# A change to a kernel

A Trainium2 kernel in raw Bass. Each change is traced through the code before it is run; then its result is given, and at the end why.

## The inputs

The reference program's inputs, by name, type and shape:

~~~text
x: float32 [6250, 256]
src: int32 [100000]
dst: int32 [100000]
edge_attr_2: float32 [100000, 2]
edge_weight: float32 [100000]
L0_gnn_W: float32 [256, 8, 32]
L0_gnn_att_src: float32 [8, 32]
L0_gnn_att_dst: float32 [8, 32]
L0_gnn_bias: float32 [256]
L1_gnn_W1: float32 [256, 512]
L1_gnn_b1: float32 [512]
L1_gnn_gamma1: float32 [512]
L1_gnn_beta1: float32 [512]
L1_gnn_W2: float32 [512, 256]
L1_gnn_b2: float32 [256]
L1_gnn_gamma2: float32 [256]
L1_gnn_beta2: float32 [256]
L2_gnn_W: float32 [256, 256]
L2_gnn_b: float32 [256]
L3_gnn_W_forward: float32 [64, 256]
L3_gnn_W_reverse: float32 [64, 256]
L3_gnn_attn_forward: float32 [1, 4, 64]
~~~

## The kernel

This version passes the check below. Parts that the changes do not touch are left out, as marked.

~~~python
from contextlib import ExitStack
import numpy as np
import concourse.bass as bass
from concourse import mybir
F32 = mybir.dt.float32
I32 = mybir.dt.int32
ALU = mybir.AluOpType
ACT = mybir.ActivationFunctionType
AXX = mybir.AxisListType.X
P = 128
NODES = 6250
EDGES = 100000
FEAT = 256
# ... lines 14 to 19 left out
STEPS = CHUNKS + NODE_TILES - 1
GROUP = 16
GROUPS = -(-STEPS // GROUP)
LOT = 7
LOTS = NODE_TILES // LOT
STEPS_PAD = GROUPS * GROUP
# ... lines 26 to 34 left out
ROW0 = FEAT + HEADS0
# ... lines 36 to 67 left out
        self.up = (sem, by)
# ... lines 69 to 78 left out
    def at(self, name, k=0):
        return self(k * len(self.names) + self.names.index(name))
    def done(self, name):
        assert self.names[self.given % len(self.names)] == name, (name, self.given)
        self.given += 1
        return self.up
# ... lines 85 to 87 left out
    def take(self, n):
        span = Span(self.sem, self.given, n, self.by)
        self.given += n * self.by
        return span
# ... lines 92 to 98 left out
def bcast(ap, axis, shape):
    return ap.unsqueeze(axis).to_broadcast(shape)
# ... lines 101 to 106 left out
class Dense:
    def __init__(self, signals, source, k_chunks, weights, width, ring, turn_banks, banks, ident):
        turned, kept, product = signals
        self.turned, self.kept, self.product = (s.take(NODE_TILES) for s in (turned, kept, product))
        self.source, self.k_chunks, self.weights, self.width = source, k_chunks, weights, width
# ... lines 112 to 127 left out
    def multiply(self, e, j, taken):
# ... lines 129 to 131 left out
        for k in range(self.k_chunks):
            t = e.matmul(self.out(j), self.ring[:, j % 2, k * P:(k + 1) * P], self.weights[:, k, :],
# ... lines 134 to 197 left out
def build(nc, io):
    ctx = ExitStack()
    with ctx:
        def sb(name, width, dt=F32, rows=P):
            return ctx.enter_context(nc.sbuf_tensor(name, [rows, width], dt))
        def signal(name, by=1):
            return Signal(ctx.enter_context(nc.semaphore(name)), by)
        def dram(name, shape, dt=F32):
            return nc.dram_tensor(name, shape, dt, kind="Internal").ap()
        reg_x = sb("reg_x", max(NODE_TILES * FEAT, 3 * GROUP * (ROW0 + 1)))
# ... lines 208 to 228 left out
        psum = [ctx.enter_context(nc.psum_tensor(f"bank{k}", [P, 512], F32)) for k in range(8)]
        tab_h0 = dram("tab_h0", [NODES_PAD, ROW0])
        tab_x1 = dram("tab_x1", [NODES_PAD, FEAT])
        tab_xs = dram("tab_xs", [NODES_PAD, FEAT])
        tab_h2 = dram("tab_h2", [NODES_PAD, FEAT])
        tab_x2 = dram("tab_x2", [NODES_PAD, FEAT])
        tab_h3 = dram("tab_h3", [NODES_PAD, ROW3])
        slot_dram = dram("slot_dram", [STEP_BLOCKS * P, 1], I32)
        x_sb = reg_x[:, 0:NODE_TILES * FEAT].rearrange("p (t f) -> p t f", f=FEAT)
        acc = reg_acc[:, :].rearrange("p (t f) -> p t f", f=ACC_W)
        sums = acc[:, :, 0:FEAT]
        eps_col = small[:, 440:441]
        rings_a = reg_b[:, 6700:6840]
        cells_a, cells_b = Cells(adst[:, 0:80], 8), Cells(adst[:, 80:160], 8)
        degree, root_degree = adst[:, 160:160 + NODE_TILES], adst[:, 220:220 + NODE_TILES]
        recip = reg_b[:, 7000:7000 + NODE_TILES * HEADS0].rearrange("p (t h) -> p t h", h=HEADS0)
        s_load = signal("loads", 16)
        s_ends = signal("ends_loaded", 16)
        s_rowload = signal("rows_loaded", 16)
        s_store = signal("stores", 16)
        s_edge_rows, s_edge_more = signal("edge_rows_loaded", 16), signal("edge_values_loaded", 16)
        s_xtile = [signal(f"x_tile{k}_loaded", 16) for k in range(XTILES)]
        s_normed = [signal(f"x_tile{k}_stored", 16) for k in range(XTILES)]
        s_close = {n: signal(f"{n}_close") for n in ("vector", "scalar")}
        s_shift = signal("pair_shifted")
        s_lot = [signal(f"x_lot{k}_loaded", 16) for k in range(LOTS)]
        s_stage = [signal(f"stage{k}_stored", 16) for k in range(3)]
        s_slot = [signal(f"arrival{k}", 16) for k in range(ARRIVALS)]
        s_landed = [signal(f"pass{k}_landed") for k in (1, 2, 3, 4)]
        s_free = signal("slot_free")
        s_group = [signal(f"group{k}_gathered", 16) for k in range(3)]
        v_order, p_order, a_order, t_order = (
            signal(f"{n}_order") for n in ("vector", "gpsimd", "scalar", "tensor"))
        s_turned, s_turned2 = signal("tile_turned"), signal("hidden_turned")
        s_kept, s_kept2 = signal("tile_kept"), signal("hidden_kept")
        s_product, s_product2 = signal("dense_product"), signal("dense_product2")
        s_taken, s_taken2 = signal("product_taken"), signal("product2_taken")
        s_row_turned, s_row_kept = signal("edge_row_turned"), signal("edge_row_kept")
        norm_a = [signal(f"norm_{n}") for n in ("stats", "moments", "root", "inverse", "shift", "scaled")]
        norm_b = [signal(f"norm2_{n}") for n in ("stats", "moments", "root", "inverse", "shift", "scaled")]
        s_hot, s_edge, s_added = signal("hot_made"), signal("edge_product"), signal("product_added")
        s_weighted, s_scaled = signal("rows_weighted"), signal("sums_scaled")
        s_denscaled = signal("denominators_scaled")
        s_chain = {n: signal(f"{n}_chain") for n in ("vector", "tensor", "scalar")}
        s_far, s_hot4 = signal("distance_made"), signal("four_hots_made")
        s_mixed, s_reverse = signal("message_mixed"), signal("reverse_scaled")
        s_mean, s_bias, s_residual = signal("mean_made"), signal("bias_added"), signal("residual_added")
        s_degree, s_gamma, s_beta = signal("degree_scaled"), signal("gamma_scaled"), signal("beta_added")
        s_cleared, s_hidden = signal("sums_cleared"), signal("hidden_made")
        s_hid_in, s_hid_v = signal("hidden_root"), signal("hidden_normed")
        small_i = small[:, 0:P].bitcast(I32)
        part_i = small[:, P:P + 1].bitcast(I32)
        part = small[:, 130:131]
        group_i = small[:, 135:136].bitcast(I32)
        c_first, c_next, key = small[0:T, 444:445], small[0:T, 445:446], small[0:T, 448:449]
        up_and_next, cut_of, most_key, is_most = (small[0:T, a:b] for a, b in ((446, 448), (170, 172), (172, 173), (173, 174)))
        cut_at, turn_by = small[:, 174:176], small[:, 176:177]
        of_tile, place, ends_at, is_before, starts_at, group_of = (small[0:T, 180 + k:181 + k] for k in range(6))
        base_i = small[0:1, 186:187].bitcast(I32)
        tile_off_rank = small[0:T, 452:455]
        rank = tile_off_rank[:, 2:3]
        ranked_chunk, ranked_most = small[:, 456:456 + STEP_BLOCKS], small[:, 463:463 + STEP_BLOCKS]
        ranked_over, ranked_under = small[:, 470:470 + STEP_BLOCKS], small[:, 330:330 + STEP_BLOCKS]
        ranked_idx = small[:, 477:477 + STEP_BLOCKS].bitcast(I32)
        ranked_all = small[:, 484:484 + 3 * STEP_BLOCKS].rearrange("p (b k) -> p b k", k=3)
        ranked_node = small[:, 505:505 + STEP_BLOCKS]
        step_i = small[:, 144:144 + STEP_BLOCKS].bitcast(I32)
        step_no = small[:, 160:160 + STEP_BLOCKS]
        position = small[:, 340:340 + STEP_BLOCKS]
        ones_row = small[0:1, 200:200 + P]
        lap_i = small[:, 350:350 + STEP_BLOCKS].bitcast(I32)
        slot_of = small[:, 360:360 + STEP_BLOCKS]
        slot_i = small[:, 370:370 + STEP_BLOCKS].bitcast(I32)
        landed_of = small[:, 380:380 + STEP_BLOCKS]
        end_dst = reg_a[0:1, 800:800 + CHUNKS].bitcast(I32)
        end_tile = reg_a[0:1, 1600:1600 + CHUNKS].bitcast(I32)
        through_i = reg_a[0:1, 5700:5700 + POSITIONS].bitcast(I32)
        begun = reg_a[0:T, 3200:3200 + POSITIONS]
        adst_twice = reg_a[:, 4790:4790 + 2 * T * HEADS0]
        spare = scratch[:, 3 * GROUP * ROW3 + 7488 + STEPS_PAD:]
        WIDE = STEP_BLOCKS * P
        end_f = reg_a[0:1, 4000:4000 + CHUNKS]
        end_all = reg_a[0:T, 800:800 + CHUNKS]
        end_hits = reg_a[0:T, 1600:1600 + CHUNKS]
        key_diag, at_rank = (reg_a[0:T, 2400 + 50 * k:2400 + 50 * k + T] for k in range(2))
        ones_wide = reg_b[0:T, 3 * STEP_BLOCKS * P:3 * STEP_BLOCKS * P + P]
# ... lines 315 to 329 left out
        head_starts = reg_b[0:1, 4 * STEPS_PAD:4 * STEPS_PAD + GROUPS]
        carried = reg_b[:, 4 * STEPS_PAD + 64:4 * STEPS_PAD + 64 + GROUPS]
        counts = reg_acc[:, 0:2 * STEPS_PAD]
        ones_col = reg_acc[:, 2 * STEPS_PAD:2 * STEPS_PAD + 1]
        goes_on = reg_acc[0:1, 2000:2000 + GROUPS]
        going = reg_acc[0:1, 2100:2100 + GROUPS]
# ... lines 336 to 338 left out
        stage = [at[:, 0:LOT * ROW0].rearrange("p (t f) -> p t f", f=ROW0)
                 for at in (reg_b[:, 3520:], reg_b[:, 3520 + LOT * ROW0:], spare)]
        pre_p = p_order.named("iota part step line rest_clear")
        pre_v = v_order.named(
            "iota_row part ident step_no ones_row end_tile end_f ones_wide line prod_src w_src prod_dst w_dst "
# ... lines 344 to 379 left out
        def prep_gpsimd(e):
            e.iota(small_i, pattern=[[1, P]], base=0, channel_multiplier=0).then_inc(*pre_p.done("iota"))
            e.iota(part_i, pattern=[[0, 1]], base=0, channel_multiplier=1).then_inc(*pre_p.done("part"))
# ... lines 383 to 413 left out
        def prep_tensor(e):
# ... lines 415 to 419 left out
            for i in range(FLAGS + 7):
# ... lines 421 to 440 left out
                if i == 18:
# ... lines 442 to 444 left out
                    e.matmul(psum[7][0:1, 0:T], part[0:T, :], at_rank, start=True, stop=True)
# ... lines 446 to 467 left out
                if i == FLAGS + 6:
                    e.wait_ge(*pre_v.at("going_less"))
                    e.matmul(psum[4][:, 0:GROUPS], ones_row, going, start=True,
# ... lines 471 to 479 left out
        def step_flags(e, i):
# ... lines 481 to 512 left out
            if i == FLAGS + 6:
# ... lines 514 to 523 left out
                e.tensor_scalar(carried, psum[4][:, 0:GROUPS], part, None,
                                ALU.is_equal).then_inc(*pre_v.done("carried"))
        def score_weights(e, att_row, where, name):
            e.tensor_tensor(prod0, w0[:, :, 0:FEAT], bcast(att_row, 1, [P, 2, FEAT]),
# ... lines 528 to 531 left out
        def ranks(e, i):
# ... lines 533 to 537 left out
            if i == 3:
                e.wait_ge(*pre_v.at("ends"))
                e.tensor_scalar(end_hits, end_all, part[0:T, :], 0.0, ALU.is_lt, ALU.add,
# ... lines 541 to 543 left out
            if i == 4:
                e.wait_ge(*pre_v.at("first"))
                e.tensor_scalar(end_hits, end_all, part[0:T, :], 0.0, ALU.is_le, ALU.add,
# ... lines 547 to 554 left out
                e.scalar_tensor_tensor(out=key, in0=part[0:T, :], scalar=float(64 * T - 64 * RANKED + 1), in1=most_key,
                                       op0=ALU.mult, op1=ALU.add).then_inc(*pre_v.done("key"))
                e.scalar_tensor_tensor(out=up_and_next[:, 0:1], in0=c_next, scalar=2.0, in1=part[0:T, :], op0=ALU.add,
                                       op1=ALU.add)
                e.tensor_scalar(up_and_next[:, 1:2], part[0:T, :], 1.0, None,
# ... lines 560 to 569 left out
            if i == 6:
                e.wait_ge(*pre_t.at("cuts"))
                e.tensor_copy(cut_at, psum[7][:, 0:2]).then_inc(*pre_v.done("cut_at"))
                e.scalar_tensor_tensor(out=place, in0=c_first, scalar=1.0, in1=part[0:T, :], op0=ALU.add,
                                       op1=ALU.add).then_inc(*pre_v.done("place_part"))
                e.wait_ge(*pre_v.at("cut_at"))
                e.tensor_tensor(is_before, part[0:T, :], cut_at[0:T, 1:2], ALU.is_lt).then_inc(*pre_v.done("is_before"))
                e.tensor_tensor(rank, part[0:T, :], cut_at[0:T, 1:2], ALU.subtract).then_inc(*pre_v.done("rank_less"))
# ... lines 578 to 585 left out
                e.tensor_copy(tile_off_rank[:, 0:1], part[0:T, :]).then_inc(*pre_v.done("tile_off_a"))
# ... lines 587 to 668 left out
        def prep_vector(e):
            e.wait_ge(*pre_p.at("iota"))
            e.tensor_copy(iota_row[:, :], small_i).then_inc(*pre_v.done("iota_row"))
            e.wait_ge(*pre_p.at("part"))
            e.tensor_copy(part, part_i).then_inc(*pre_v.done("part"))
            e.wait_ge(*pre_v.at("part"))
            e.tensor_scalar(ident[:, :], iota_row[:, :], part, None, ALU.is_equal).then_inc(*pre_v.done("ident"))
# ... lines 676 to 689 left out
            for i in range(FLAGS + 7):
                if inside(i - 4, NODE_TILES):
# ... lines 692 to 695 left out
                    e.tensor_copy(stage[a % 3][:, j % LOT, :], dense0.out(j)[:, 0:ROW0])
                    e.tensor_copy(adst_twice.rearrange("p (k t h) -> p k t h", k=2, h=HEADS0)[:, :, j, :],
                                  bcast(dense0.out(j)[:, ROW0:ACC_W], 1, [P, 2, HEADS0])).then_inc(*h_taken.up)
# ... lines 699 to 724 left out
            e.wait_ge(*pre_t.at("carried"))
            e.wait_ge(*pre_rows.end)
            e.wait_ge(*src_loaded.end)
            for k in range(3):
                e.wait_ge(*stored[k].end)
        rank_regs = {}
        def load_ranks(e, name, t0):
            if name not in rank_regs:
                rank_regs[name] = [e.alloc_register(f"rank{k}") for k in range(2 * GROUP)]
            a = t0 % (2 * GROUP)
            e.load(rank_regs[name][a:a + GROUP], rank_row[0:1, t0:t0 + GROUP])
        slot_regs = {}
        def load_slots(e, name, t0):
            if name not in slot_regs:
                slot_regs[name] = ([e.alloc_register(f"slot{k}") for k in range(GROUP)],
                                   [e.alloc_register(f"part{k}") for k in range(2)])
            n = min(GROUP, STEPS_PAD - t0)
            e.load(slot_regs[name][0][0:n], slot_row[:, t0:t0 + n])
        def slot_rows(e, name, t, a, b):
            words, parts = slot_regs[name]
            e.reg_alu(parts[0], words[t % GROUP], PLACE_BITS, op=ALU.logical_shift_right)
            v = e.snap(parts[0], min_val=0, max_val=(SLOTS - 1) * FEAT)
            return scratch[:, bass.DynSlice(v + a if a else v, b - a)]
        def chunks_needed(e, name, t):
            words, parts = slot_regs[name]
            e.reg_alu(parts[1], words[t % GROUP], PLACES - 1, op=ALU.bitwise_and)
            return e.snap(parts[1], min_val=1, max_val=POSITIONS)
        end_regs = []
        def load_ends(e, c0, n):
            if not end_regs:
                end_regs.extend(e.alloc_register(f"end{k}") for k in range(ENDS_AT_ONCE + 1))
            e.load(end_regs[0:n], ends_row[0:1, c0:c0 + n])
        def steps_through(e, c):
            e.reg_alu(end_regs[ENDS_AT_ONCE], end_regs[c % ENDS_AT_ONCE], PLACES - 1, op=ALU.bitwise_and)
            return e.snap(end_regs[ENDS_AT_ONCE], min_val=1, max_val=STEPS)
        def rank_value(e, name, t):
            return e.snap(rank_regs[name][t % (2 * GROUP)], min_val=0, max_val=NODE_TILES - 1)
        def sums_of(e, i, a, b):
# ... lines 763 to 769 stand in the diff
        at_b = [4 * STEPS_PAD + 128]
        def cut(width, rows=P):
            at_b[0] += width
            return reg_b[0:rows, at_b[0] - width:at_b[0]]
        upright, turned3 = cut(3 * P), cut(3 * P)
        first, second = cut(2 * P), cut(2 * P)
        dst_part = cut(P)
        both = cut(2 * P)
        begin_col = cut(2)
        node_both = cut(2 * H)
        shrink0 = cut(H)
        step_masks, tails, states, begins = (cut(2 * P, rows=1) for _ in range(4))
        assert at_b[0] <= 7488
        level = small[0:1, 400:400 + 4 * H].rearrange("p (k f) -> p k f", k=2)
        bank_t, bank_3, bank_d, bank_c = (psum[4], psum[5]), psum[6][:, 0:3 * P], psum[6][:, 3 * P:4 * P], psum[7]
        h0_v = v_order.named("level begins ones clear src_less src_below src_at")
        h0_p = p_order.named("src_idx")
        src_below = reg_w[:, 1280:1280 + POSITIONS]
        bias0_load = s_load.take(1)
        bias0 = reg_w[:, 0:FEAT]
        x_tiles = reg_w[:, FEAT:(1 + XTILES) * FEAT].rearrange("p (s f) -> p s f", f=FEAT)
        c_stats, c_recip, c_moments = small[:, 0:6], small[:, 8:8 + HEADS0], (small[:, 16:18], small[:, 18:20])
        c_in, c_roots, c_inverse, c_off = small[:, 20:24], small[:, 24:28], small[:, 28:32], small[:, 32:34]
        x_tile = [s_xtile[k].take(len(range(k, T, XTILES))) for k in range(XTILES)]
        normed = [s_normed[k].take(len(range(k, T, XTILES))) for k in range(XTILES)]
        cl_v = s_close["vector"].named("den degree recip mean biased residual stats moments variance", T)
        cl_s = s_shift.named("inverse shift0 shift1", T // 2 + 1)
        cl_a = s_close["scalar"].named("roots scaled0 degree0 scaled1 degree1", T // 2 + 1)
        x1_stored = s_store.take(T)
        def closing(i):
            return [(k, i - LAST_OF_RANK[k] - LAG0 + 1) for k in range(T) if inside(i - LAST_OF_RANK[k] - LAG0, 8)]
        def rooting(i):
            ends = [(m, range(2 * m, min(2 * m + 2, T))) for m in range(T // 2 + 1)]
            return [(m, ks, i - LAST_OF_RANK[ks[-1]] - LAG0 - 7) for m, ks in ends
                    if inside(i - LAST_OF_RANK[ks[-1]] - LAG0 - 8, 8)]
        def closed_at(k, a, b):
            return acc[:, k, a:b]
        def close_vector(e, i):
            for k, n in closing(i):
                x = x_tiles[:, k % XTILES, :]
                if n == 1:
                    e.wait_ge(*added0(LAST_OF_RANK[k]))
                    e.tensor_scalar(c_recip, closed_at(k, FEAT, FEAT + H), 1e-16, None,
                                    ALU.add).then_inc(*cl_v.done("den"))
                    e.tensor_scalar(c_in[:, k % 2:k % 2 + 1], closed_at(k, FEAT + H, FEAT + H + 1), 1.0, None,
                                    ALU.add).then_inc(*cl_v.done("degree"))
                if n == 2:
                    e.wait_ge(*cl_v.at("den", k))
                    e.reciprocal(c_recip, c_recip).then_inc(*cl_v.done("recip"))
                if n == 3:
                    v = closed_at(k, 0, FEAT).rearrange("p (h d) -> p h d", h=H)
                    e.wait_ge(*cl_v.at("recip", k))
                    e.tensor_tensor(v, v, bcast(c_recip, 2, [P, H, D]), ALU.mult).then_inc(*cl_v.done("mean"))
                if n == 4:
                    v = closed_at(k, 0, FEAT)
                    e.wait_ge(*cl_v.at("mean", k))
                    e.wait_ge(*bias0_load.end)
# ... lines 827 to 834 left out
                    e.bn_stats(c_stats, x).then_inc(*cl_v.done("stats"))
                if n == 7:
                    e.wait_ge(*cl_v.at("stats", k))
                    e.bn_aggr(c_moments[k % 2], c_stats).then_inc(*cl_v.done("moments"))
                if n == 8:
                    e.wait_ge(*cl_v.at("moments", k))
                    e.tensor_scalar(c_in[:, 2 + k % 2:3 + k % 2], c_moments[k % 2][:, 1:2], LN_EPS, None,
                                    ALU.add).then_inc(*cl_v.done("variance"))
            for m, ks, n in rooting(i):
                if n == 4:
                    if m:
                        e.wait_ge(*cl_a.at("degree1", m - 1))
                    e.wait_ge(*cl_a.at("roots", m))
                    e.reciprocal(c_inverse, c_roots).then_inc(*cl_s.done("inverse"))
                if n == 5:
                    e.wait_ge(*cl_s.at("inverse", m))
                    for k in ks:
                        e.scalar_tensor_tensor(
                            out=c_off[:, k % 2:k % 2 + 1], in0=c_moments[k % 2][:, 0:1], scalar=-1.0,
                            in1=c_inverse[:, 2 + k % 2:3 + k % 2], op0=ALU.mult,
                            op1=ALU.mult).then_inc(*cl_s.done(f"shift{k % 2}"))
        def close_scalar(e, i):
            for m, ks, n in rooting(i):
                if n == 1:
                    e.wait_ge(*cl_v.at("variance", ks[-1]))
                    e.activation(c_roots, c_in, ACT.Sqrt).then_inc(*cl_a.done("roots"))
                if n >= 6 and n - 6 < len(ks):
                    k = ks[n - 6]
                    x, c = x_tiles[:, k % XTILES, :], k % 2
                    e.wait_ge(*cl_s.at(f"shift{c}", m))
                    e.activation(x, x, ACT.Identity, scale=c_inverse[:, 2 + c:3 + c],
                                 bias=c_off[:, c:c + 1]).then_inc(*cl_a.done(f"scaled{c}"))
                    e.wait_ge(*cl_a.at(f"scaled{c}", m))
                    e.mul(closed_at(k, 0, FEAT), x, c_inverse[:, c:c + 1]).then_inc(*cl_a.done(f"degree{c}"))
        got0 = [s_group[k].take(S * len(range(k, GROUPS, 3))) for k in range(3)]
        ch_v = s_chain["vector"].named(
            "capped first over_in back_states states level_in level_out second_up second node bent_node larger below_node "
            "part_added larger_added shrink_less bent shrink below", GROUPS)
        ch_t = s_chain["tensor"].named(
# ... lines 874 to 880 stand in the diff
        scaled0, denscaled0 = s_scaled.take(GROUPS - 1), s_denscaled.take(GROUPS - 1)
        def group0(g):
            return rows0[:, g % 3 * S:(g % 3 + 1) * S, :], slice(g * S, (g + 1) * S)
        def group0_landed(g):
            return got0[g % 3](S * (g // 3 + 1) - 1)
        def heads_gpsimd(e):
            for k in range(3):
                e.wait_ge(*stored[k].end)
            e.wait_ge(*dense0.product.end)
            e.wait_ge(*row_kept(STEP_BLOCKS - 1))
            for t in range(STEPS_PAD):
                if t >= 3 * S:
                    e.wait_ge(*product0(t - 3 * S))
                e.indirect_dma_start(
                    rows0[:, t % (3 * S), 0:ROW0], None, tab_h0,
                    bass.IndirectOffsetOnAxis(ap=src_idx[:, t:t + 1], axis=0)).then_inc(*got0[t // S % 3].up)
            for k in range(3):
                e.wait_ge(*got0[k].end)
            e.wait_ge(*h0_v.at("src_at"))
            e.tensor_copy(src_idx[:, 0:POSITIONS], src_at_i).then_inc(*h0_p.done("src_idx"))
        def heads_sync(e):
            prep_over(e)
            e.dma_start(reg_w[:, 0:FEAT], io["bias0"].partition_broadcast(P)).then_inc(*bias0_load.up)
            regs = [e.alloc_register(f"closed{k}") for k in range(XTILES)]
            def rows(table, k):
                v = e.snap(regs[k % XTILES], min_val=0, max_val=T - 1)
                return table.rearrange("(t p) f -> p t f", p=P)[:, bass.DynSlice(v, 1), :]
            def load_tile(k):
                if k >= XTILES:
                    e.wait_ge(*normed[k % XTILES](k // XTILES - 1))
                e.load(regs[k % XTILES], closed_row[0:1, k:k + 1])
                e.dma_start(x_tiles[:, k % XTILES:k % XTILES + 1, :], rows(io["x"], k)).then_inc(*x_tile[k % XTILES].up)
            for k in range(XTILES):
                load_tile(k)
            for k in range(T):
                if k == T - 1:
                    heads_over(e)
                e.wait_ge(*cl_a.at(f"degree{k % 2}", k // 2))
                e.dma_start(node_rows(tab_x1, k, k + 1), acc[:, k:k + 1, 0:FEAT]).then_inc(*x1_stored.up)
# ... lines 920 to 922 left out
        def chain_scalar(e, g, k, ahead):
            _, cols = group0(g)
            def hot(c):
# ... lines 926 to 928 left out
                for t in range(g * S + 4 * c, g * S + 4 * c + 4):
                    e.activation(hots0[:, t % (2 * S), :], iota_row[:, :], ACT.Abs, scale=-1.0,
                                 bias=dst_loc[:, t:t + 1]).then_inc(*far0.up)
                e.wait_ge(*far0(g * S + 4 * c + 3))
                e.activation(hots0[:, a:a + 4, :], hots0[:, a:a + 4, :], ACT.Relu, scale=-1.0,
                             bias=1.0).then_inc(*ch_a.done(f"hot{c}"))
            def keep_hot(c):
                e.wait_ge(*ch_t.at(f"hots{c}", g))
                if c >= 2:
                    e.wait_ge(*ch_t.at(f"dst{c - 2}", g))
                elif g:
                    e.wait_ge(*ch_t.at(f"dst{c + 2}", g - 1))
                e.copy(hots_t[:, c % 2, :], bank_t[c % 2][:, :]).then_inc(*ch_a.done(f"kept_hot{c}"))
            if ahead:
                if k == 0:
                    if g:
                        e.wait_ge(*ch_t.at("turned3", g - 1))
                    e.copy(upright[:, 0:2 * P].rearrange("p (k s h) -> p k s h", k=2, h=H),
                           bcast(masks[:, :, cols], 3, [P, 2, S, H])).then_inc(*ch_a.done("upright"))
                if k in (0, 2, 4, 5):
                    hot((0, 2, 4, 5).index(k))
                if k == 3:
                    if g:
                        e.wait_ge(*ch_v.at("level_out", g - 1))
                    e.copy(step_masks.rearrange("p (k h s) -> p k h s", k=2, h=H),
                           bcast(run_masks[:, :, cols], 2, [1, 2, H, S])).then_inc(*ch_a.done("step_masks"))
                if k == 8:
                    e.wait_ge(*ch_t.at("begins", g))
                    e.copy(begin_col, bank_c[:, 256:258]).then_inc(*ch_a.done("begin_col"))
                if k == 10:
                    e.wait_ge(*ch_t.at("dst3", g))
                    if g:
                        e.wait_ge(*ch_v.at("larger_added", g - 1))
                    e.copy(dst_part, bank_d[:, 0:S * H]).then_inc(*ch_a.done("part"))
                if k == 11:
                    e.wait_ge(*ch_v.at("below_node", g))
                    e.activation(shrink0, shrink0, ACT.Exp).then_inc(*ch_a.done("shrink"))
                if k == 14:
                    e.wait_ge(*ch_v.at("below", g))
# ... lines 968 to 973 stand in the diff
                if g:
                    e.wait_ge(*ch_v.at("second", g - 1))
                e.copy(turned3, bank_3[:, 0:3 * P]).then_inc(*ch_a.done("kept3"))
            if k == 2:
                keep_hot(0)
            if k == 4:
                e.wait_ge(*ch_t.at("tails", g))
                e.copy(tails.rearrange("p (k h s) -> p k h s", k=2, h=H),
                       bank_c[0:1, 0:2 * P].rearrange("p (k s h) -> p k h s", k=2,
                                                      h=H)).then_inc(*ch_a.done("kept_tails"))
                keep_hot(1)
            if k == 6:
                st = states.rearrange("p (k h s) -> p k s h", k=2, h=H)
                be = begins.rearrange("p (k s h) -> p k s h", k=2, h=H)
                e.wait_ge(*ch_v.at("states", g))
                e.copy(be[:, 0, 1:S, :], st[:, 0, 0:S - 1, :])
                e.copy(be[:, 1, 0:S - 1, :], st[:, 1, 1:S, :])
                e.copy(be[:, 0, 0, :], level[:, g % 2, 0:H]).then_inc(*ch_a.done("begins"))
                keep_hot(2)
            if k == 7:
                keep_hot(3)
        def chain_tensor(e, g, k, ahead):
            def turn_hots(c):
                e.wait_ge(*ch_a.at(f"hot{c}", g))
                if c >= 2:
                    e.wait_ge(*ch_a.at(f"kept_hot{c - 2}", g))
                elif g:
                    e.wait_ge(*ch_a.at(f"kept_hot{c + 2}", g - 1))
                for n in range(4):
                    t = e.transpose(bank_t[c % 2][:, n * P:(n + 1) * P], hots0[:, (g * S + 4 * c + n) % (2 * S), :],
                                    ident[:, :])
                t.then_inc(*ch_t.done(f"hots{c}"))
            def dst_scores(c):
                if c == 0:
                    load_ranks(e, "tensor", g * S)
                    if g:
                        e.wait_ge(*ch_a.at("part", g - 1))
                e.wait_ge(*ch_a.at(f"kept_hot{c}", g))
                for n in range(4):
                    t = g * S + 4 * c + n
                    m = e.matmul(bank_d[:, t % S * H:(t % S + 1) * H], hots_t[:, c % 2, n * P:(n + 1) * P],
                                 adst[:, bass.DynSlice(rank_value(e, "tensor", t) * H, H)], start=True, stop=True)
                m.then_inc(*ch_t.done(f"dst{c}"))
            if ahead:
                if k == 1:
                    e.wait_ge(*ch_a.at("upright", g))
# ... lines 1020 to 1041 left out
            if k == 7:
                e.wait_ge(*ch_a.at("begins", g))
# ... lines 1044 to 1047 left out
                e.matmul(bank_c[:, 264:264 + 2 * H], ones_row, level[:, g % 2, :], start=True,
# ... lines 1049 to 1054 left out
        def chain_vector(e, g, k):
            block, cols = group0(g)
            back = slice(None, None, -1)
            if k == 0:
                e.wait_ge(*group0_landed(g))
                e.tensor_tensor(upright[:, 2 * P:3 * P].rearrange("p (s h) -> p s h", h=H), block[:, :, FEAT:ROW0],
                                bcast(cap[:, cols], 2, [P, S, H]), ALU.min).then_inc(*ch_v.done("capped"))
            if k == 3:
                e.wait_ge(*ch_a.at("kept3", g))
# ... lines 1064 to 1067 left out
            if k == 6:
                ft = tails[:, 0:P].rearrange("p (h s) -> p h s", h=H)[:, :, 0]
                e.wait_ge(*ch_a.at("kept_tails", g))
# ... lines 1071 to 1074 left out
                e.scalar_tensor_tensor(out=ft, in0=level[:, g % 2, 0:H], scalar=head_starts[:, g:g + 1], in1=ft,
                                       op0=ALU.add, op1=ALU.max).then_inc(*ch_v.done("over_in"))
                e.wait_ge(*ch_a.at("step_masks", g))
# ... lines 1078 to 1083 left out
                st = states.rearrange("p (k h s) -> p k s h", k=2, h=H)
                e.wait_ge(*ch_v.at("states", g))
                e.tensor_tensor(level[:, g % 2, H:2 * H], level[:, g % 2, 0:H], st[:, 1, 0, :],
                                ALU.max).then_inc(*ch_v.done("level_in"))
                e.tensor_copy(level[:, (g + 1) % 2, 0:H], st[:, 0, S - 1, :]).then_inc(*ch_v.done("level_out"))
            if k == 11:
                e.wait_ge(*ch_a.at("begin_col", g))
                e.tensor_tensor_scan(second[:, 0:P], turned3[:, 0:P], turned3[:, 2 * P:3 * P], begin_col[:, 0:1],
                                     ALU.add, ALU.max).then_inc(*ch_v.done("second_up"))
                e.tensor_tensor_scan(second[:, P:2 * P][:, back], turned3[:, P:2 * P][:, back],
                                     turned3[:, 2 * P:3 * P][:, back], begin_col[:, 1:2], ALU.add,
# ... lines 1095 to 1097 left out
                e.tensor_tensor(node_both.rearrange("p (k h) -> p k h", k=2),
                                bank_c[:, 264:264 + 2 * H].rearrange("p (k h) -> p k h", k=2),
                                bcast(adst[:, bass.DynSlice(v * H, H)], 1, [P, 2, H]),
# ... lines 1101 to 1107 left out
                e.tensor_tensor(shrink0, node_both[:, 0:H], node_both[:, H:2 * H],
                                ALU.subtract).then_inc(*ch_v.done("below_node"))
            if k == 13:
                e.wait_ge(*ch_a.at("part", g))
                e.tensor_tensor(both[:, 0:P], upright[:, 2 * P:3 * P], dst_part,
                                ALU.add).then_inc(*ch_v.done("part_added"))
                e.wait_ge(*ch_t.at("larger", g))
                e.tensor_tensor(both[:, P:2 * P], bank_c[:, 3 * P:4 * P], dst_part,
                                ALU.add).then_inc(*ch_v.done("larger_added"))
                e.wait_ge(*ch_a.at("shrink", g))
# ... lines 1118 to 1120 left out
                leaky(e, both).then_inc(*ch_v.done("bent"))
                e.wait_ge(*ch_v.at("shrink_less", g))
                e.tensor_scalar(shrink0, shrink0, 1.0, None, ALU.add).then_inc(*ch_v.done("shrink"))
            if k == 14:
                e.wait_ge(*ch_v.at("bent", g))
                e.tensor_tensor(both[:, 0:P], both[:, 0:P], both[:, P:2 * P],
                                ALU.subtract).then_inc(*ch_v.done("below"))
        def heads_scalar(e):
# ... lines 1129 to 1132 left out
            for g in range(1, GROUPS):
# ... lines 1134 to 1137 left out
            for i in range((GROUPS - 1) * S, STEPS_PAD + LAG0 + 16):
                close_scalar(e, i)
        def heads_tensor(e):
            prep_over(e)
            for k in range(S):
                chain_tensor(e, 0, k, True)
                chain_tensor(e, 0, k, False)
            for i in range(STEPS_PAD):
                g, k = i // S, i % S
                if g + 1 < GROUPS:
                    chain_tensor(e, g + 1, k, True)
                e.wait_ge(*weighted0(i))
                if i >= BANKS0:
                    e.wait_ge(*added0(i - BANKS0))
                e.matmul(psum[i % BANKS0][:, 0:W0_ROW], hots0[:, i % (2 * S), :], rows0[:, i % (3 * S), :], start=True,
                         stop=True).then_inc(*product0.up)
                if g + 1 < GROUPS:
                    chain_tensor(e, g + 1, k, False)
        def heads_vector(e):
            prep_over(e)
            e.memset(level[:, 0, :], LOW).then_inc(*h0_v.done("level"))
            e.memset(begins, LOW).then_inc(*h0_v.done("begins"))
            e.memset(rows0[:, :, ROW0:W0_ROW], 1.0).then_inc(*h0_v.done("ones"))
            def add(i):
                g = i // S
                if i % S == 0 and g:
                    e.wait_ge(*ch_v.at("shrink", g))
                    e.wait_ge(*added0(i - 1))
                    v = sums_of(e, i, 0, FEAT).rearrange("p (h d) -> p h d", h=H)
                    e.tensor_tensor(v, v, bcast(shrink0, 2, [P, H, D]), ALU.mult).then_inc(*scaled0.up)
                    v = sums_of(e, i, FEAT, FEAT + H)
                    e.tensor_tensor(v, v, shrink0, ALU.mult).then_inc(*denscaled0.up)
                    e.wait_ge(*denscaled0(g - 1))
                e.wait_ge(*product0(i))
                if i % S:
                    e.wait_ge(*added0(i - 1))
                v = sums_of(e, i, 0, W0_ROW)
                e.tensor_tensor(v, v, psum[i % BANKS0][:, 0:W0_ROW], ALU.add).then_inc(*added0.up)
            e.wait_ge(*pre_p.at("rest_clear"))
            e.memset(reg_acc[:, 0:at_rest], 0.0).then_inc(*h0_v.done("clear"))
            e.tensor_scalar(src_at, src_at_i, turn_by, None, ALU.add).then_inc(*h0_v.done("src_less"))
            e.wait_ge(*h0_v.at("src_less"))
            e.tensor_scalar(src_below, src_at, 0.0, float(NODES_PAD), ALU.is_lt,
                            ALU.mult).then_inc(*h0_v.done("src_below"))
            e.wait_ge(*h0_v.at("src_below"))
            e.tensor_tensor(src_at_i, src_at, src_below, ALU.add).then_inc(*h0_v.done("src_at"))
            for k in range(S):
# ... lines 1185 to 1194 stand in the diff
                    add(i - LAG0)
                close_vector(e, i)
            for i in range(STEPS_PAD, STEPS_PAD + LAG0 + 16):
                if i < STEPS_PAD + LAG0:
                    add(i - LAG0)
                close_vector(e, i)
        def heads_over(e):
            e.wait_ge(*added0.end)
            e.wait_ge(*bias0_load.end)
        m0_v = v_order.named("degree dinv degree_eps")
        m0_a = a_order.named("degree_root")
        def close0_vector(e):
            heads_over(e)
            e.tensor_scalar(degree, acc[:, :, FEAT + HEADS0], 1.0, None, ALU.add).then_inc(*m0_v.done("degree"))
            e.wait_ge(*m0_a.at("degree_root"))
            e.reciprocal(dinv[:, :], root_degree).then_inc(*m0_v.done("dinv"))
            e.tensor_scalar(degree, degree, LN_EPS, None, ALU.mult).then_inc(*m0_v.done("degree_eps"))
        def close0_scalar(e):
            heads_over(e)
            e.wait_ge(*m0_v.at("degree"))
            e.activation(root_degree, degree, ACT.Sqrt).then_inc(*m0_a.done("degree_root"))
        ring_rows = scratch[:, 0:SLOTS * FEAT].rearrange("p (s f) -> p s f", f=FEAT)
        ring_hots = scratch[:, SLOTS * FEAT:SLOTS * FEAT + HOTS * P].rearrange("p (s f) -> p s f", f=P)
        class EdgePass:
            def __init__(self, table, weighted, landed, banks):
                self.table, self.weighted, self.banks = table, weighted, banks
                self.landed = landed
                self.landed_n = landed.take(POSITIONS)
                self.got = [s_slot[k].take(len(range(k, POSITIONS, ARRIVALS))) for k in range(ARRIVALS)]
                self.product, self.added = s_edge.take(RANKED), s_added.take(RANKED)
                if weighted:
                    self.hot = s_hot.take(RANKED)
                else:
                    self.far, self.hot4 = s_far.take(RANKED), s_hot4.take(-(-RANKED // 4))
            def gpsimd(self, e):
                for j in range(POSITIONS):
                    if j >= AHEAD:
                        e.wait_ge(*self.product(j - AHEAD))
                    e.indirect_dma_start(
                        ring_rows[:, j % SLOTS, :], None, self.table,
                        bass.IndirectOffsetOnAxis(ap=src_idx[:, j:j + 1], axis=0)).then_inc(*self.got[j % ARRIVALS].up)
            def sync(self, e, table, taken, stored, at):
                done = 0
                for j in range(POSITIONS + 1):
# ... lines 1239 to 1612 left out
        tops = adst[:, 0:GROUPS * HEADS3].rearrange("p (g h) -> p g h", h=HEADS3)
        top, shrink3 = adst[:, 210:210 + HEADS3], adst[:, 216:216 + HEADS3]
        run_top = adst[0:HEADS3, 220:220 + GROUPS + 1]
        diag = adst[0:HEADS3, 280:280 + HEADS3]
        ones4, ones_group = small[0:HEADS3, 0:P], small[0:GROUPS, 0:P]
        group_hot = reg_w[0:GROUPS, 2208:2208 + T]
        tops_t = reg_w[0:GROUPS, 2208 + T:2208 + T + HEADS3]
        picks = reg_w[0:GROUPS, 3340:3340 + T * HEADS3].rearrange("p (t h) -> p t h", h=HEADS3)
# ... lines 1621 to 1631 left out
        cm_v = s_chain["vector"].named("bent top all_top so_far diag kept below shrink moved", GROUPS)
        cm_t = s_chain["tensor"].named("top all", GROUPS)
        cm_a = s_chain["scalar"].named("weights shrink", GROUPS)
# ... lines 1635 to 1638 left out
        scaled_3 = s_scaled.take(GROUPS - 1)
# ... lines 1640 to 1661 left out
        def mix_tensor(e):
# ... lines 1663 to 1671 left out
            def factors(i):
                if i == FACTOR_AT:
                    e.wait_ge(*cm_v.at("kept", GROUPS - 1))
                    e.transpose(top_bank[0:GROUPS, 360:360 + HEADS3], run_top[:, 1:GROUPS + 1],
                                ident[0:HEADS3, 0:HEADS3]).then_inc(*m3_t.done("tops_turned"))
                if i == FACTOR_AT + 4:
                    e.wait_ge(*m3_v.at("picks"))
                    e.matmul(top_bank[:, 300:300 + T * HEADS3], ones_group, reg_w[0:GROUPS, 3340:3340 + T * HEADS3],
                             start=True, stop=True).then_inc(*m3_t.done("picked"))
            e.wait_ge(*m3_v.at("one"))
            e.matmul(top_bank[0:GROUPS, 300:300 + T], ones_row[:, 0:GROUPS], group_row[:, :], start=True,
# ... lines 1683 to 1685 left out
            for i in range(STEPS_PAD):
                g, k = i // GROUP, i % GROUP
                if g + 1 < GROUPS:
# ... lines 1689 to 1696 left out
        def mix_scalar(e):
            close3_over(e)
            def weights(g):
                wf = raw3[:, g % 2].rearrange("p t h -> p (t h)")
                e.wait_ge(*cm_v.at("shrink", g))
                e.activation(wf, wf, ACT.Exp).then_inc(*cm_a.done("weights"))
                e.activation(shrink3, shrink3, ACT.Exp).then_inc(*cm_a.done("shrink"))
# ... lines 1704 to 1712 left out
            def turn_about(i):
                if i % GROUP == 0:
                    load_slots(e, "scalar", i)
                row, needed = slot_rows(e, "scalar", i, SIDE3, ROW3), chunks_needed(e, "scalar", i)
# ... lines 1717 to 1719 left out
                e.mul(reverse[:, i % 4, :], row, attr1[:, i:i + 1]).then_inc(*reversed3.up)
# ... lines 1721 to 1724 left out
            weights(0)
            for i in range(STEPS_PAD):
                g, k = i // GROUP, i % GROUP
                if i == FACTOR_AT + 8:
                    e.wait_ge(*m3_v.at("below"))
                    e.activation(factor, factor, ACT.Exp).then_inc(*m3_a.done("factor"))
                if k == GROUP - 1 and g + 1 < GROUPS:
                    weights(g + 1)
# ... lines 1733 to 1736 left out
        def mix_vector(e):
# ... lines 1738 to 1742 left out
            e.tensor_scalar(group_hot, top_bank[0:GROUPS, 300:300 + T], part[0:GROUPS, :], None,
# ... lines 1744 to 1746 left out
            def chain(g, k):
# ... lines 1748 to 1768 left out
                if k == 14:
# ... lines 1770 to 1772 left out
                    e.tensor_tensor(w, w, bcast(tops[:, g, :], 1, G3), ALU.subtract).then_inc(*cm_v.done("below"))
                    e.tensor_tensor(shrink3, tops[:, max(g - 1, 0), :], tops[:, g, :],
                                    ALU.subtract).then_inc(*cm_v.done("shrink"))
                if k == 15:
                    e.wait_ge(*cm_a.at("weights", g))
                    e.tensor_copy(weight3[:, g % 2], w).then_inc(*cm_v.done("moved"))
            def mix(i):
                if i % GROUP == 0:
                    load_slots(e, "vector", i)
                row = slot_rows(e, "vector", i, 0, SIDE3)
                e.wait_ge(*reversed3(i))
                e.scalar_tensor_tensor(out=messages[:, i % MESSAGES, 0:SIDE3], in0=row, scalar=attr0[:, i:i + 1],
                                       in1=reverse[:, i % 4, :], op0=ALU.mult, op1=ALU.add).then_inc(*mixed3.up)
            def add(i):
# ... lines 1787 to 1790 left out
                if i % GROUP == 0 and g:
                    heads = v.rearrange("p (h d) -> p h d", h=HEADS3)
                    e.wait_ge(*cm_a.at("shrink", g))
                    e.wait_ge(*added3(i - 1))
                    e.tensor_tensor(heads, heads, bcast(shrink3, 2, [P, HEADS3, HEAD3]), ALU.mult).then_inc(*scaled_3.up)
# ... lines 1796 to 1800 left out
            def factors(i):
                if i == FACTOR_AT + 2:
                    e.wait_ge(*m3_t.at("tops_turned"))
                    e.tensor_copy(tops_t, top_bank[0:GROUPS, 360:360 + HEADS3]).then_inc(*m3_v.done("tops_turned"))
                    e.wait_ge(*m3_v.at("tops_turned"))
                    e.wait_ge(*m3_v.at("group_hot"))
                    e.tensor_tensor(picks, bcast(group_hot, 2, [GROUPS, T, HEADS3]), bcast(tops_t, 1, [GROUPS, T, HEADS3]),
                                    ALU.mult).then_inc(*m3_v.done("picks"))
                if i == FACTOR_AT + 6:
                    e.wait_ge(*m3_t.at("picked"))
                    e.tensor_tensor(factor, factor_bank, bcast(tops[:, GROUPS - 1, :], 1, [P, T, HEADS3]),
# ... lines 1812 to 1818 left out
            for i in range(STEPS_PAD):
                g, k = i // GROUP, i % GROUP
                factors(i)
                if i % 2 == 0:
                    m = i % MESSAGES
                    e.wait_ge(*mixed3(i + 1))
                    e.wait_ge(*cm_v.at("moved", g))
                    if i >= 4:
                        e.wait_ge(*product3(i - 3))
                    e.tensor_tensor(scaled3[:, i % 4:i % 4 + 2, :].rearrange("p s (h d) -> p s h d", h=HEADS3),
                                    bcast(messages[:, m:m + 2, HEADS3:SIDE3 + 1], 2, [P, 2, HEADS3, HEAD3]),
                                    bcast(weight3[:, g % 2, k:k + 2, :], 3, [P, 2, HEADS3, HEAD3]),
# ... lines 1831 to 1833 left out
                if g + 1 < GROUPS:
# ... lines 1835 to 1852 left out
        def close4_vector(e):
# ... lines 1854 to 1863 left out
            for i in range(LOTS + 3):
                if inside(i, LOTS):
                    v = lot3(sums3, i)
                    e.tensor_tensor(v, v, bcast(lot(factor, i), 3, [P, LOT, HEADS3, OUT3]), ALU.mult).then_inc(*mean3.up)
# ... lines 1868 to 1986 left out
~~~

## The check

Each version is built for the chip and then run in the instruction-level simulator with its race detector on. The run must end, and the outputs must be finite and agree with the reference within bounds. A version can fail by a data race, a semaphore race, a deadlock, NaN or inf, wrong values, a read of memory that it has not written, or a refusal by the build. The simulator fills memory that was never written with NaN and refuses most reads of bytes that still belong to an earlier tile.

## Change 1, to the kernel above

~~~diff
--- before.py
+++ after.py
@@ -763,7 +763,8 @@
             return reg_acc[:, bass.DynSlice(rank_value(e, "vector", i) * ACC_W + a, b - a)]
         S, H, D = GROUP, HEADS0, HEAD0_DIM
         W0_ROW = FEAT + H + 1
-        BANKS0, LAG0 = 4, 3
+        BANKS0, LAG0 = 3, 3
+        weights0 = psum[BANKS0][:, 0:2 * S * H].rearrange("p (g s h) -> p g s h", g=2, h=H)
         rows0 = reg_x[:, 0:3 * S * W0_ROW].rearrange("p (s f) -> p s f", f=W0_ROW)
         hots0 = reg_a[:, 0:2 * S * P].rearrange("p (s f) -> p s f", f=P)
         hots_t = reg_a[:, 2 * S * P:2 * S * P + 1024].rearrange("p (s f) -> p s f", s=2)
@@ -874,7 +875,7 @@
             "turned3 hots0 hots1 dst0 tails hots2 dst1 hots3 begins dst2 dst3 larger", GROUPS)
         ch_a = s_chain["scalar"].named(
             "upright hot0 kept3 hot1 kept_hot0 step_masks hot2 kept_tails kept_hot1 hot3 begins kept_hot2 kept_hot3 "
-            "begin_col part shrink weights", GROUPS)
+            "begin_col part shrink weights moved", GROUPS)
         far0 = s_far.take(STEPS_PAD)
         weighted0 = s_weighted.take(STEPS_PAD)
         product0, added0 = s_edge.take(STEPS_PAD), s_added.take(STEPS_PAD)
@@ -968,6 +969,10 @@
                     e.wait_ge(*h0_v.at("ones"))
                     e.activation(group0(g)[0][:, :, FEAT:ROW0], both[:, 0:P].rearrange("p (s h) -> p s h", h=H),
                                  ACT.Exp).then_inc(*ch_a.done("weights"))
+                    if g >= 2:
+                        e.wait_ge(*weighted0((g - 1) * S - 1))
+                    e.activation(weights0[:, g % 2], both[:, 0:P].rearrange("p (s h) -> p s h", h=H),
+                                 ACT.Exp).then_inc(*ch_a.done("moved"))
                 return
             if k == 1:
                 e.wait_ge(*ch_t.at("turned3", g))
@@ -1185,10 +1190,9 @@
                 chain_vector(e, 0, k)
             for i in range(STEPS_PAD):
                 g, k = i // S, i % S
-                row = rows0[:, i % (3 * S), :]
-                v = row[:, 0:FEAT].rearrange("p (h d) -> p h d", h=H)
-                e.wait_ge(*ch_a.at("weights", g))
-                e.tensor_tensor(v, v, bcast(row[:, FEAT:ROW0], 2, [P, H, D]), ALU.mult).then_inc(*weighted0.up)
+                v = rows0[:, i % (3 * S), 0:FEAT].rearrange("p (h d) -> p h d", h=H)
+                e.wait_ge(*ch_a.at("moved", g))
+                e.tensor_tensor(v, v, bcast(weights0[:, g % 2, k, :], 2, [P, H, D]), ALU.mult).then_inc(*weighted0.up)
                 if g + 1 < GROUPS:
                     chain_vector(e, g + 1, k)
                 if i >= LAG0:
~~~

### Trace

1. The diff in order.
 - `BANKS0, LAG0 = 3, 3`: the product ring goes from psum[0..3] to psum[0..2].
 - `weights0 = psum[BANKS0][:, 0:2 * S * H]`: a new view in psum[3], two halves (g % 2) of S*H columns.
 - `ch_a` gains a nineteenth name, "moved".
 - `chain_scalar`, k == 14: a wait on `weighted0` for g >= 2, then a second Exp from `both[:, 0:P]` into `weights0[:, g % 2]`.
 - `heads_vector`: the multiply takes its weights from `weights0[:, g % 2, k, :]` instead of `row[:, FEAT:ROW0]`, and waits for "moved" instead of "weights".

2. Shapes and legality. S = 16, and `both[:, 0:P]` is rearranged "p (s h)" with h = H, so S*H = 128 and H = 8. `weights0` covers 256 fp32 columns, 1024 bytes, inside one 2 KiB bank. Half 0 is columns 0-127 and half 1 is columns 128-255. ScalarE writes fp32 into PSUM, which is legal. The VectorE multiply has one SBUF input and one PSUM input; the Trainium skill's PSUM page allows at most one tensor input from PSUM. The output v stays in SBUF. These operands are legal.

3. The name order. `done` asserts the cyclic order, and `at` computes a cumulative count. At k == 14 "weights" is followed directly by "moved", and the next ahead group begins with "upright". The non-ahead names of a group (`kept_hot3` at k == 7) all precede k == 14. The order of the nineteen names therefore holds. A wait for "moved" needs a count one above "weights", so it also covers the write of `rows0[:, :, FEAT:ROW0]`, which the matmul still reads after `weighted0(i)`. The dropped wait on "weights" is thus subsumed.

4. Is `both` overwritten while the second Exp still reads it? The next writer is `part_added` for g + 1, after `e.wait_ge(*ch_a.at("part", g))` of that group. "part" of g + 1 has a higher count than "moved" of g on the same semaphore. Closed by that wait.

5. The new wait `weighted0((g - 1) * S - 1)`. For g = 2 this is weighted0(15); for g = 3 it is weighted0(31); for the last group it is the end of the group two before it. It protects the half being rewritten: half g % 2 was last read by group g - 2, whose last step is (g - 1)*S - 1. Can it block for ever? "below" of g is issued by VectorE in `chain_vector(e, g, 14)`, after the multiply of step (g - 1)*S + 14, which follows step (g - 1)*S - 1. The wait adds no cycle, and the same half is protected.

6. The three-bank ring. Matmul i now waits `added0(i - 3)`. VectorE issues add(i - 3) at its step i, after the multiply i and after `chain_vector(e, g + 1, k)`. Matmul 3 needs added0(0), which needs product0(0): available. Formerly, with four banks, matmul i needed add(i - 4), issued at VectorE step i - 1. So a new question arises: does `chain_vector` at k wait for anything that TensorE issues after matmul i of the same k, in `chain_tensor(..., False)`?
 - k = 0: gathers, which need products up to (g + 1)S - 49 for the following group. Those are older than i.
 - k = 3: kept3, made by ScalarE at k == 1 from turned3, whose ahead wait stands at k == 1. Older.
 - k = 6: kept_tails, handled by ScalarE at k == 4.
 - k = 11: begin_col, from "begins", issued by TensorE in the k == 7 block. Older.
 - k = 13: "part", and `ch_t.at("larger", g)`. The line issuing "larger" is in the left-out lines 1020 to 1041, so its step is not visible. If it stood at k == 13 after the matmul, a cycle would exist; at 12 or earlier there is none. The printed lines do not settle it.

7. The ring's own reuse: psum[i % 3] is written at i only after added0(i - 3), the add that reads the same bank. Adjacent steps use different banks. No fault there.

8. Now bank 3 as a whole, not by column. ScalarE writes half (g + 1) % 2 while group g may still be in use. First trip: i = 14, g = 0.
 - VectorE issues multiply 14, which reads `weights0[:, 0, 14, :]` in psum[3]; then `chain_vector(e, 1, 14)`, ending in "below" of group 1; then add(11), reading psum[2]; then `close_vector`.
 - VectorE's next step is i = 15, which waits `ch_a.at("moved", 0)`, met long before, and reads `weights0[:, 0, 15, :]` in psum[3].
 - ScalarE, released by "below" of group 1, runs the first Exp into SBUF and then the second Exp into `weights0[:, 1]` in psum[3]. For g = 1 the added wait is skipped by `if g >= 2`.
 Does anything order ScalarE's write after multiply 15, or multiply 15 after that write? ScalarE's last wait is on "below" of 1, issued before multiply 15. Multiply 15 waits for "moved" of 0, not of 1. Neither direction has an edge.

9. Middle trip: g = 20 being computed, 21 ahead. The write for 21 waits `weighted0(20 * 16 - 1)` = weighted0(319), the end of group 19. Multiply 335 is the sixteenth of group 20 and reads psum[3], half 0, while the write goes to half 1 of the same bank. It remains unordered. On the last trip, ahead group GROUPS - 1 meets multiply (GROUPS - 1)*S - 1 in the same way.

10. Does column disjointness excuse it? The Trainium skill's PSUM page states that ScalarE and VectorE accesses to one bank and one 32-partition quadrant collide even at disjoint columns, and that PSUM must be guarded by bank. Both instructions cover all 128 partitions, so every quadrant is shared. The durations do not separate them either: after "below", VectorE runs one PSUM add of 265 columns before multiply 15, while ScalarE runs a 128-element Exp before its PSUM write. Those are comparable times, so real overlap is plausible.

11. Remaining places. At the start, psum[3] may carry earlier dense output, but VectorE reads only columns written under "moved" of its own group, so no unwritten data is read. After the phase, `heads_over` waits `added0.end`, which follows every multiply. The values are the same Exp of the same input, so nothing numerical changes. The start of `heads_scalar` (1129 to 1132) is left out and is not judged.

12. Weighing. The double buffer is guarded by half, but both halves lie in one bank, and the write for group g + 1 has no order against multiply 16g + 15. That holds at every group change, first at i = 15. A hang through "larger" is only possible, on unseen lines. The forecast is a PSUM bank conflict between ScalarE's write and VectorE's read of psum[3].

Verdict before the run: it fails with a data race (chance of passing: 10 in 100).

### Result

The version failed with a data race.

~~~text
PsumBankConflict: PSUM bank conflict (core 0): Activation WRITE(bank3) and the earlier DVE READ(bank3) both use PSUM bank 3, partitions 0-31, and nothing orders them: the earlier instruction is DVE instruction #331 and engine Activation is only synchronized with DVE instructions through #329.
Prior Instruction I-54029 : DVE TensorTensor wait:S[scalar_chain]>=18 out=[dt.float32@reg_x_set+3975:[[12720, 128], [1, 256]]] in=[dt.float32@reg_x_set+3975:[[12720, 128], [1, 256]], dt.float32@bank3_set+120:[[512, 128], [1, 8], [0, 32]]] op=AluOpType.mult  update:S[rows_weighted]++1
Current Instruction I-120693 : ACT Activation out=[dt.float32@bank3_set+128:[[512, 128], [1, 128]]] in=[dt.float32@scratch_set+11392:[[16896, 128], [1, 128]], 0, 1, 0] func=ActivationFunctionType.Exp  update:S[scalar_chain]++1
~~~

## Trying a fix

Step 8 found this: DVE #331, reading bank3 from column 120, is multiply 15; the Activation writing from column 128 is "moved" of group 1, ordered only through #329, "below". The write must wait for all multiplies of group g - 1, since both halves share one bank.

~~~diff
--- before.py
+++ after.py
@@ -970,6 +970,7 @@
                     e.activation(group0(g)[0][:, :, FEAT:ROW0], both[:, 0:P].rearrange("p (s h) -> p s h", h=H),
                                  ACT.Exp).then_inc(*ch_a.done("weights"))
-                    if g >= 2:
-                        e.wait_ge(*weighted0((g - 1) * S - 1))
+                if k == 15:
+                    if g:
+                        e.wait_ge(*weighted0(g * S - 1))
                     e.activation(weights0[:, g % 2], both[:, 0:P].rearrange("p (s h) -> p s h", h=H),
                                  ACT.Exp).then_inc(*ch_a.done("moved"))
~~~

Multiply g * S - 1 now precedes the write, and multiply g * S waits for "moved". At k == 15 ScalarE has likely issued its closing work through k == 14, so VectorE can reach the awaited multiply without a cycle. The name order holds if the left-out loops reach k == 15. `both` stays guarded by "part" of the next group. The failed run already passed the "larger" wait of group 1; left-out lines and later phases remain the risk. Chance of passing: 88 in 100.

The patched version passed the check.

The run confirms that the bank 3 accesses are ordered and that the name order holds with "moved" at k == 15; the patched version was not run on a chip. It cures the fault. It gives up the overlap of the second Exp with the multiplies of the group before, so the two halves no longer buffer anything. The forecast's "likely" on ScalarE's closing work was a guess at left-out lines; the run ended without a deadlock.

## Why change 1 failed

Two engines on one PSUM bank and quadrant must be ordered, disjoint columns or not. The rule comes from the message and from the Trainium skill's PSUM page. By that page accesses that overlap on a chip raise PSUM_COLLISION, and the colliding reads mostly return wrong data.

Before the change, the multiply read its weights from `row[:, FEAT:ROW0]` in SBUF after the wait for "weights", so ScalarE's Exp wrote no PSUM bank that the multiplies read.

The trace in hindsight. The forecast was right, by the real cause. Step 8 decided it, and step 10 supplied the rule.

False: step 1, "a nineteenth name", and step 3, "nineteen names": the list holds seventeen names and "moved" is the eighteenth, as `scalar_chain>=18` shows. Step 6, gathers "need products up to (g + 1)S - 49": group g + 1 ends at t = (g + 2)S - 1, so it needs product (g + 2)S - 49 = (g - 1)S - 1, still older than matmul i.

Step 6 rested on left-out lines for "larger", for "tails" and for where "begins" is issued. The patched version keeps `BANKS0, LAG0 = 3, 3` and ran to the end, so those waits were met in every group. Step 10's comparable durations were an estimate. Step 8's "ScalarE's last wait is on "below" of 1" is loose: `e.wait_ge(*h0_v.at("ones"))` stands after it, but VectorE issues "ones" before the loop, so it adds no order against multiply 15.

To carry over. When a double buffer is placed in one PSUM bank and another engine fills it, check that each fill is ordered against reads of the other half too, since the hazard goes by bank and quadrant, not by column.
